# A change to a kernel

A Trainium2 kernel in raw Bass. Each change is traced through the code before it is run; then its result is given, and at the end why.

## The inputs

From the reference program:

~~~python
kernel_name = 'mk_metaformer_d1_conv_nchw256_0f2dba'
_drawn_inputs = setup_inputs
def setup_inputs(seed: int = 0):
    np.random.seed(seed)
    _w = jnp.asarray
    def _rec_inputs():
        import jax
        import jax.numpy as jnp
        _gk = jax.random.key(seed)
        x = -0.0009896 + 1 * jax.random.normal(jax.random.fold_in(_gk, 1), (2, 256, 56, 56), jnp.float32)
        return x
    x = _rec_inputs()
    def _L0_conv_setup():
        import jax, jax.numpy as jnp
        import numpy as np
        K = 7
        NH = 8
        def _window_start(L, k):
            i = jnp.arange(L)
            return jnp.clip(i - k // 2, 0, L - k)
        key = jax.random.key(seed)
        ks = jax.random.split(key, 5)
        B, C, H, W = (2, 256, 56, 56)
        return {'x': jax.random.normal(ks[0], (B, C, H, W), dtype=jnp.float32), 'w_qkv': jax.random.normal(ks[1], (3 * C, C), dtype=jnp.float32) * 0.02, 'b_qkv': jnp.zeros((3 * C,), dtype=jnp.float32), 'rpb': jax.random.normal(ks[2], (NH, 2 * K - 1, 2 * K - 1), dtype=jnp.float32) * 0.02, 'w_proj': jax.random.normal(ks[3], (C, C), dtype=jnp.float32) * 0.02, 'b_proj': jnp.zeros((C,), dtype=jnp.float32)}
    _L0_conv_all = _L0_conv_setup()
    _L0_conv_in = {k: v for k, v in _L0_conv_all.items() if k in ('w_qkv', 'b_qkv', 'rpb', 'w_proj', 'b_proj', )}
    del _L0_conv_all
    def _L0_ffn_setup():
        import jax, jax.numpy as jnp
        import numpy as np
        TOP_K = 2
        key = jax.random.key(seed)
        ks = jax.random.split(key, 4)
        B, L, D, H, E = (8, 4096, 256, 1024, 8)
        s = 0.02
        return {'x': jax.random.normal(ks[0], (B, L, D), jnp.float32), 'Wg': jax.random.normal(ks[1], (D, E), jnp.float32) * s, 'bg': jnp.zeros((E,), jnp.float32), 'W1': jax.random.normal(ks[2], (E, D, H), jnp.float32) * s, 'b1': jnp.zeros((E, H), jnp.float32), 'W2': jax.random.normal(ks[3], (E, H, D), jnp.float32) * s, 'b2': jnp.zeros((E, D), jnp.float32)}
    _L0_ffn_all = _L0_ffn_setup()
    _L0_ffn_in = {k: v for k, v in _L0_ffn_all.items() if k in ('Wg', 'bg', 'W1', 'b1', 'W2', 'b2', )}
    del _L0_ffn_all
    return {
        "x": x,
        "L0_conv_w_qkv": _L0_conv_in["w_qkv"],
        "L0_conv_b_qkv": _L0_conv_in["b_qkv"],
        "L0_conv_rpb": _L0_conv_in["rpb"],
        "L0_conv_w_proj": _L0_conv_in["w_proj"],
        "L0_conv_b_proj": _L0_conv_in["b_proj"],
        "L0_ffn_Wg": _L0_ffn_in["Wg"],
        "L0_ffn_bg": _L0_ffn_in["bg"],
        "L0_ffn_W1": _L0_ffn_in["W1"],
        "L0_ffn_b1": _L0_ffn_in["b1"],
        "L0_ffn_W2": _L0_ffn_in["W2"],
        "L0_ffn_b2": _L0_ffn_in["b2"],
    }
def setup_inputs(seed=0):
    import zlib
    import numpy as np
    out = dict(_drawn_inputs(seed))
    spreads = {'L0_conv_b_qkv': (0.0, 0.1),
     'L0_conv_b_proj': (0.0, 0.1),
     'L0_ffn_bg': (0.0, 0.1),
     'L0_ffn_b1': (0.0, 0.307),
     'L0_ffn_b2': (0.0, 0.1)}
    factors = {'L0_conv_w_qkv': 3.096, 'L0_conv_rpb': 28.237}
    for name, (base, spread) in spreads.items():
        noise = np.random.default_rng([zlib.crc32(name.encode()), seed]).standard_normal(out[name].shape)
        drawn = base * np.exp(spread * noise) if base else spread * noise
        out[name] = jnp.asarray(drawn.astype(out[name].dtype))
    for name, factor in factors.items():
        out[name] = (out[name] * factor).astype(out[name].dtype)
    return out
~~~

## The kernel

This version passes the check below. Parts that the changes do not touch are left out, as marked.

~~~python
import math
import concourse.bass as bass
from concourse import mybir
from contextlib import ExitStack
F32 = mybir.dt.float32
F16 = mybir.dt.float16
BF16 = mybir.dt.bfloat16
I32 = mybir.dt.int32
U32 = mybir.dt.uint32
ALU = mybir.AluOpType
ACT = mybir.ActivationFunctionType
AX = mybir.AxisListType
B, C, H, W = 2, 256, 56, 56
TOKENS = B * H * W
KC = C // 128
# ... lines 16 to 18 left out
TQ = QR * QC
QT = 112
HP = NH // 2
VW = 4 * HD + 2
VROW = HP * VW
KR, KCOL = QR + WIN - 1, QC + WIN - 1
KEYS = KR * KCOL
BANDS = H // QR
COLS = W // QC
BAND = QR * W
GROUPS = TOKENS // BAND
TPG = BAND // QT
TILES = TOKENS // QT
KC_ROWS = KR // 2
CK = KC_ROWS * KCOL
MODC = 24
NEG = -30000.0
BIAS_R, BIAS_C = KR + HALF * 2, KCOL + HALF * 2
PAD_R, PAD_C = BIAS_R + QR - 1, BIAS_C + QC - 1
# ... lines 38 to 49 stand in the diff
GPS, XS_RING = 4, 4
STEPS_C = (TOKENS // 128 + GPS - 1) // GPS
LAST_G = TOKENS // 128 - GPS * (STEPS_C - 1)
WSCALE = 64.0
EW = KC * FH
WCH = EW // 2
MAXT = (TOKENS + ST - 1) // ST
def row_offset(r):
    return 0 if r == 0 else (-2 * HALF if r == BANDS - 1 else -HALF)
def key_col(t):
    return min(max(QC * t - HALF, 0), W - KCOL)
def split_on_act(act, w_in, hi):
    act.activation(hi, w_in, ACT.Copy, scale=WSCALE)
    return act.activation(w_in, w_in, ACT.Copy, scale=WSCALE)
def stage_a(nc, x, wqkv, bqk, bv, rpb, w1, ident, rpb_pad, rpb_cols, qk_hi, qk_lo, v_rows, bias, w1s):
    with ExitStack() as c:
        def sb(name, shape, dt):
            return c.enter_context(nc.sbuf_tensor(name, shape, dt))
        def sem(name):
            return c.enter_context(nc.semaphore(name))
        id_a = sb("a_ident", [128, 128], F32)
        w_f = sb("a_w", [128, KC, 3 * C], F32)
        w_hi = sb("a_w_hi", [128, KC, 3 * C], F16)
        w_lo = sb("a_w_lo", [128, KC, 3 * C], F16)
# ... lines 74 to 76 left out
        xg = sb("a_x", [QT, 2, TPG, C], F32)
# ... lines 78 to 82 left out
        xt_hi = sb("a_xt_hi", [128, 2, KC, BAND], F16)
        xt_lo = sb("a_xt_lo", [128, 2, KC, BAND], F16)
        o_hi = sb("a_o_hi", [128, 2, 4, BAND], F16)
        o_lo = sb("a_o_lo", [128, 2, 4, BAND], F16)
        v_f = sb("a_v_f", [QT, 2, TPG, C], F32)
        v_sb = sb("a_v", [QT, 2, TPG * HP, VW], F16)
        w1_in = sb("a_w1_in", [128, 2, WCH], F32)
        pad = sb("a_pad", [NH, PAD_R, PAD_C], F32)
        ps_t = c.enter_context(nc.psum_tensor("a_ps_t", [128, KC, 512], F32))
        ps_q = c.enter_context(nc.psum_tensor("a_ps_q", [128, 4, 512], F32))
        ps_v = c.enter_context(nc.psum_tensor("a_ps_v", [128, 2, 512], F32))
# ... lines 94 to 128 left out
        def w1_part(n, e, s):
            return w1s[:, bass.ds(e, 1), n, s * WCH:(s + 1) * WCH].rearrange("p a n -> p (a n)")
        with nc.Block() as block:
            @block.sync
            def _(sp):
                def load(s, tok):
                    sp.dma_start(xg[:, s], x[bass.ds(tok, BAND), :].rearrange("(t p) c -> p t c", p=QT)
                                 ).then_inc(x_in[s], 16)
                def load_w1(s, e):
                    sp.dma_start(w1_in[:, s], w1[:, bass.ds(e, 1), s * WCH:(s + 1) * WCH
                                                 ].rearrange("p a n -> p (a n)")).then_inc(w1_ld[s], 16)
                def step(s, tok, e, left):
                    if left >= 1:
                        sp.wait_ge(x_used, s + 1)
                    if left >= 3:
                        load(1 - s, tok + 3 * BAND)
                    sp.wait_ge(w1_free, s + 1)
                    if e is not None:
                        load_w1(s, e)
                    sp.wait_ge(qk_out, s + 1)
                    sp.dma_start(qk_hi[:, :, bass.ds(tok, BAND)], o_hi[:, s]).then_inc(stored_hi[s], 16)
                    sp.dma_start(qk_lo[:, :, bass.ds(tok, BAND)], o_lo[:, s]).then_inc(stored_lo[s], 16)
                    sp.wait_ge(v_out, s + 1)
                    sp.dma_start(v_rows[bass.ds(tok, BAND), :].rearrange("(t p) c -> p t c", p=QT),
                                 v_sb[:, s].rearrange("p (t h) d -> p t (h d)", t=TPG)).then_inc(stored_v[s], 16)
                load(0, 0)
# ... lines 155 to 157 left out
                sp.dma_start(b_v[:, :], bv.to_broadcast([QT, C])).then_inc(consts, 16)
                load(1, BAND)
# ... lines 160 to 163 left out
                load(0, 2 * BAND)
# ... lines 165 to 168 left out
                with sp.Fori(0, GROUPS // 2 - 2) as i:
# ... lines 170 to 180 left out
            def _(dve):
# ... lines 182 to 186 left out
                def normalise(s):
                    dve.wait_ge(x_in[s], 16)
                    dve.sem_inc(x_in[s], -16)
                    for t in range(TPG):
                        last = dve.bn_stats(st6[:, s, t, :], xg[:, s, t, :])
# ... lines 192 to 196 left out
                def scale(s):
# ... lines 198 to 202 left out
                    for t in range(TPG):
                        last = dve.tensor_scalar(xn[:, s, t, :], xg[:, s, t, :], st2[:, s, t, 0:1], rs[:, s, t:t + 1],
                                                 ALU.subtract, ALU.mult)
# ... lines 206 to 210 left out
                def step(s, last):
# ... lines 212 to 215 left out
                    for m in range(4):
                        dve.wait_ge(qh_ok, m + 1)
                        b = b_qk[:, m:m + 1]
                        if m < 2:
                            for t in range(COLS):
                                low = dve.scalar_tensor_tensor(
# ... lines 222 to 224 left out
                                    ALU.add, ALU.subtract)
                        else:
                            low = dve.scalar_tensor_tensor(o_lo[:, s, m, :], ps_q[:, m, 0:BAND], b, o_hi[:, s, m, :],
                                                           ALU.add, ALU.subtract)
                        if m == 0 and not last:
                            scale(1 - s)
# ... lines 231 to 238 left out
                    for t in range(0, TPG, 2):
                        dve.wait_ge(v_ok, t // 2 + 1)
                        add = dve.tensor_tensor(v_f[:, s, t:t + 2, :],
                                                ps_v[0:QT, t // 2, :].rearrange("p (t c) -> p t c", t=2),
                                                b_v[:, :].rearrange("p (a c) -> p a c", a=1).to_broadcast([QT, 2, C]),
                                                ALU.add)
                        add.then_inc(vf_ok if t else v_read, 1)
# ... lines 246 to 248 left out
                dve.tensor_scalar(w_f[:, :, 0:C], w_f[:, :, 0:C], HD ** -0.5, None, ALU.mult).then_inc(scaled, 1)
                dve.tensor_scalar(b_qk[:, 0:2], b_qk[:, 0:2], HD ** -0.5, None, ALU.mult).then_inc(b_ok, 1)
                scale(0)
# ... lines 252 to 257 left out
                with dve.Fori(0, GROUPS // 2 - 1):
# ... lines 259 to 265 left out
            def _(act):
# ... lines 267 to 269 left out
                def roots(s):
                    act.wait_ge(var_ok, 1)
                    act.sem_inc(var_ok, -1)
                    act.activation(sd[:, s, :], st2[:, s, :, 1], ACT.Sqrt, bias=eps[:, :]).then_inc(sd_ok, 1)
# ... lines 274 to 281 left out
                def step(s, e, last):
# ... lines 283 to 286 left out
                    for m in range(4):
                        act.wait_ge(q_ok, m + 1)
                        act.activation(by_tile(o_hi, s, m), by_row(ps_q[:, m, 0:BAND]), ACT.Identity,
                                       bias=b_qk[:, m:m + 1]).then_inc(qh_ok, 1)
# ... lines 291 to 305 left out
                with act.Fori(0, GROUPS // 2 - 1) as i:
# ... lines 307 to 314 left out
            def _(pool):
# ... lines 316 to 335 left out
                for i in range(QR):
                    for h in range(2):
                        pool.dma_start(bias[h * TQ + i * QC:h * TQ + (i + 1) * QC],
                                       rpb_cols[:, h * HP:(h + 1) * HP, QR - 1 - i:QR - 1 - i + BIAS_R, :]
                                       ).then_inc(pad_in, 16)
                with pool.Fori(0, GROUPS // 2) as i:
# ... lines 342 to 350 left out
            def _(pe):
                pe.wait_ge(ident_in, 16)
                parts = ((w_hi, xt_hi), (w_hi, xt_lo), (w_lo, xt_hi))
                def transposes(s):
                    pe.wait_ge(xn_ok, 1)
                    pe.sem_inc(xn_ok, -1)
                    for k in range(KC):
# ... lines 358 to 361 left out
                def step(s, last):
                    pe.wait_ge(xt_ok, 1)
                    pe.sem_inc(xt_ok, -1)
                    for m in range(4):
                        for n in range(3 * KC):
                            (w, xx), k = parts[n % 3], n // 3
                            mm = pe.matmul(ps_q[:, m, 0:BAND], w[:, k, m * 128:(m + 1) * 128], xx[:, s, k, :],
                                           start=n == 0, stop=n == 3 * KC - 1)
                        mm.then_inc(q_ok, 1)
                    if not last:
                        transposes(1 - s)
                    for t in range(TPG):
                        if last and t % 2 == 0:
                            pe.wait_ge(v_read, GROUPS - 1 + t // 2)
                        for n in range(3 * KC):
                            (w, xx), k = parts[n % 3], n // 3
                            mm = pe.matmul(ps_v[0:QT, t // 2, (t % 2) * C:(t % 2 + 1) * C],
                                           xx[:, s, k, t * QT:(t + 1) * QT], w[:, k, 2 * C:3 * C],
                                           start=n == 0, stop=n == 3 * KC - 1)
                        if t % 2:
                            mm.then_inc(v_ok, 1)
                transposes(0)
                pe.wait_ge(w_ok, 1)
                with pe.Fori(0, GROUPS // 2 - 1):
# ... lines 386 to 389 left out
def stage_b(nc, qk_hi, qk_lo, v_rows, bias, q_mask, k_mask, ident16, attn):
    with ExitStack() as c:
        def sb(name, shape, dt):
            return c.enter_context(nc.sbuf_tensor(name, shape, dt))
        def sem(name):
            return c.enter_context(nc.semaphore(name))
# ... lines 396 to 398 left out
        id_b = sb("b_ident", [128, 128], F16)
        q_st1 = sb("b_q1", [128, 2, HP, 2, BAND], F16)
        q_st2 = sb("b_q2", [96, 2, HP, 2, BAND], F16)
        k_st1 = sb("b_k1", [128, 2, HP, KR * W], F16)
        k_st2 = sb("b_k2", [96, 2, HP, KR * W], F16)
        v_st = sb("b_v", [CK, COLS, 2, VROW], F16)
        s_sb = sb("b_s", [LANES, 4, K2], F32)
        p16 = sb("b_p16", [LANES, 4, 2 * K2 + 32], F16)
        pt_sb = sb("b_pt", [CK, 4, 8, LANES], F16)
# ... lines 408 to 410 left out
        ps_s = c.enter_context(nc.psum_tensor("b_ps_s", [128, 4, 512], F32))
        ps_p = c.enter_context(nc.psum_tensor("b_ps_p", [128, 2, 1024], F16))
# ... lines 413 to 444 left out
        def tile_of(j):
            return j // SPT if j is not None and j < STEPS and j % SPT == 0 else None
        with nc.Block() as block:
            @block.sync
            def _(sp):
# ... lines 450 to 454 left out
                def load_k(s, r0, rows):
                    for dst, row, h, src in rows:
# ... lines 457 to 518 left out
            def _(pe):
# ... lines 520 to 523 left out
                def scores(j):
# ... lines 525 to 528 left out
                    for u in range(2):
                        hp = 2 * (j % SPT) + u
                        for rows, q, k in ((128, q_st1, k_st1), (96, q_st2, k_st2)):
                            mm = pe.matmul(ps_s[:, j % 4, u * KEYS:(u + 1) * KEYS],
# ... lines 533 to 536 left out
                    mm.then_inc(s_ok, 1)
# ... lines 538 to 589 left out
            def _(dve):
# ... lines 591 to 603 left out
                def pair(off, first, last):
# ... lines 605 to 617 left out
                    def normalise(n):
# ... lines 619 to 621 left out
                        for h in range(2):
                            lanes = slice(h * TQ, (h + 1) * TQ)
                            done = dve.tensor_tensor(
# ... lines 625 to 657 left out
            def _(act):
                def exponential(j, u):
                    act.wait_ge(m_ok, 2 * j + u + 1)
                    p = s_sb[:, j % 4, u * KEYS:(u + 1) * KEYS]
                    act.activation(p, p, ACT.Exp, bias=neg_max[:, j % 4, u:u + 1], scale=-1.0).then_inc(p_ok, 1)
# ... lines 663 to 708 left out
def stage_c(nc, x, attn, wproj, bproj, wg, bg, ident, w2, consts, tri, tok_no, tiles, b1, b2, ident16, x1_out, slots_dram,
            spare, carry, w2s, keep):
    with ExitStack() as c:
        def sb(name, shape, dt):
            return c.enter_context(nc.sbuf_tensor(name, shape, dt))
        def sem(name):
            return c.enter_context(nc.semaphore(name))
# ... lines 716 to 732 left out
        at = sb("c_at", [128, KC, GPS * 128], F32)
        xt = sb("c_xt", [128, KC, GPS * 128], F32)
# ... lines 735 to 753 left out
        past = sb("c_past", [1, NT, E], F32)
        move = sb("c_move", [1, NT, E], F32)
        start = sb("c_start", [1, NT], F32)
        pad_no = sb("c_pad_no", [1, E], I32)
        expert_f = sb("c_expert_f", [1, NT], F32)
        ps_a = c.enter_context(nc.psum_tensor("c_ps_a", [128, KC, 512], F32))
        ps_p = c.enter_context(nc.psum_tensor("c_ps_p", [128, 2, 512], F32))
        ps_x = c.enter_context(nc.psum_tensor("c_ps_x", [128, KC, 512], F32))
# ... lines 762 to 765 left out
        xs16 = xs[:, :, :, :].bitcast(F16)
        xs_f = xs[:, :, :, :].bitcast(F32)
        at_expert = tc[0:1, 0:E + 1]
        tile_no = tc[0:1, E + 1:E + 1 + NT]
        full_at = tc[0:1, E + 1 + NT:E + 1 + NT + MAXT]
# ... lines 771 to 791 left out
        g_ok = sem("c_g_ok")
# ... lines 793 to 810 left out
        def w2_part(n, p):
            e, s = p // 2, p % 2
            return w2s[:, e, n, s * WCH:(s + 1) * WCH]
        parts = [list(range(2 * i, 2 * i + 2)) if i < 3 else [i + 3] for i in range(STEPS_C)]
        with nc.Block() as block:
            @block.sync
            def _(sp):
# ... lines 818 to 826 left out
                sp.dma_start(b_f[:, :], bproj.to_broadcast([128, C])).then_inc(b_ld, 16)
# ... lines 828 to 830 left out
                sp.dma_start(b_g[:, :], bg.to_broadcast([128, E])).then_inc(k_in, 16)
# ... lines 832 to 840 left out
                for i in range(STEPS_C):
# ... lines 842 to 852 left out
                    if i == 1:
                        sp.dma_start(keep["id"][:, :], ident16).then_inc(keep_in, 16)
                        sp.dma_start(keep["b1"][:, :], b1).then_inc(keep_in, 16)
                        sp.dma_start(keep["b2"][:, :, :].rearrange("p e c -> p (e c)"), b2.to_broadcast([128, E * C])
                                     ).then_inc(keep_in, 16)
                        sp.dma_start(x1_out[TOKENS:TOKENS + ST, :], x[0:ST, :]).then_inc(spare_in, 16)
                    if 2 <= i < 2 + SPARE // ST:
                        n = E * CAP + (i - 2) * ST
                        sp.dma_start(slots_dram[n:n + ST, :], spare).then_inc(spare_in, 16)
                sp.wait_ge(pad_ok, 1)
                for e in range(E // 2):
                    row = sp.value_load(pad_no[0:1, e:e + 1], min_val=0, max_val=ROWS - ST)
                    sp.dma_start(slots_dram[bass.ds(row, ST), :], spare).then_inc(pad_in, 16)
# ... lines 866 to 868 left out
                sp.wait_ge(spare_in, 16 * (SPARE // ST + 1))
                sp.wait_ge(pad_in, 16 * E)
            @block.tensor
            def _(pe):
                def turn(dst, src, n, done):
                    for k in range(KC):
                        for g in range(n):
                            last = pe.transpose(dst[:, k, g * 128:(g + 1) * 128], src[:, g, k * 128:(k + 1) * 128], id_c[:, :])
                    last.then_inc(done, 1)
                def turn_attention(i):
# ... lines 879 to 881 left out
                    turn(ps_a, a_sb[:, i % 2], groups(i), a_tr)
                def project(i):
# ... lines 884 to 886 left out
                    for g in range(groups(i)):
                        out = ps_p[:, g // 2, (g % 2) * C:(g % 2 + 1) * C]
                        pe.matmul(out, even[:, :], b_rows[:, :], start=True, stop=False)
                        for k in range(KC):
                            last = pe.matmul(out, at[:, k, g * 128:(g + 1) * 128], w_p[:, k, :], start=False, stop=k == KC - 1)
                    last.then_inc(p_ok, 1)
                def turn_xn(i):
# ... lines 894 to 896 left out
                    turn(ps_x, xn[:, i % 2], groups(i), x_tr)
# ... lines 898 to 909 left out
                def gate_logits(i):
# ... lines 911 to 913 left out
                    for g in range(groups(i)):
                        for k in range(KC):
                            last = pe.matmul(ps_g[:, g * E:(g + 1) * E], xt[:, k, g * 128:(g + 1) * 128], w_g[:, k, :],
                                             start=k == 0, stop=k == KC - 1)
                    last.then_inc(g_ok, 1)
# ... lines 919 to 935 left out
            def _(act):
# ... lines 937 to 941 left out
                def roots(i):
                    act.wait_ge(var_ok, i + 1)
                    n = groups(i)
                    act.activation(sd[:, i % 2, 0:n], st2[:, i % 2, 0:n, 1], ACT.Sqrt, bias=eps[:, :]).then_inc(sd_ok, 1)
                def normalise(i):
# ... lines 947 to 949 left out
                    for g in range(groups(i)):
                        last = act.activation(xn[:, i % 2, g, :], x1[:, i % 2, g, :], ACT.Identity,
                                              bias=shift[:, i % 2, g:g + 1], scale=rs[:, i % 2, g:g + 1])
# ... lines 953 to 959 left out
                def take_xn(i):
                    act.wait_ge(x_tr, i + 1)
                    n = groups(i) * 128
                    act.copy(xt[:, :, 0:n], ps_x[:, :, 0:n]).then_inc(xt_ok, 1)
                def high_w2(p):
                    act.wait_ge(w2_ld[p % 2], 16 * (p // 2 + 1))
                    act.activation(w2_part(0, p), w_in[:, p % 2], ACT.Copy, scale=WSCALE).then_inc(w2_hi, 1)
# ... lines 967 to 979 left out
                for e in range(E // 2, E):
                    row = act.value_load(pad_no[0:1, e:e + 1], min_val=0, max_val=ROWS - ST)
                    act.dma_start(slots_dram[bass.ds(row, ST), :], spare).then_inc(pad_in, 16)
            @block.gpsimd
            def _(pool):
                def send(i):
                    pool.wait_ge(lo_ok, i + 1)
                    pool.wait_ge(row_ok, i + 1)
                    s = i % XS_RING
                    for b in range(2 * groups(i)):
                        pool.indirect_dma_start(out=slots_dram, out_offset=bass.IndirectOffsetOnAxis(
                            ap=slot[:, s, b:b + 1], axis=0), in_=xs[:, s, b // 2, :], in_offset=None).then_inc(sent[s], 16)
                for i in range(STEPS_C):
                    send(i)
# ... lines 994 to 996 left out
            def _(dve):
# ... lines 998 to 1015 left out
                def residual(i):
# ... lines 1017 to 1022 left out
                    if n == GPS:
                        dve.tensor_tensor(x1[:, s].rearrange("p (b g) c -> p b (g c)", b=2), ps_p[:, :, :],
                                          x_sb[:, s].rearrange("p (b g) c -> p b (g c)", b=2), ALU.add).then_inc(add_ok, 1)
                    else:
                        dve.tensor_tensor(x1[:, s, 0, :], ps_p[:, 0, 0:C], x_sb[:, s, 0, :], ALU.add).then_inc(add_ok, 1)
# ... lines 1028 to 1034 left out
                def scales(i):
# ... lines 1036 to 1038 left out
                    dve.scalar_tensor_tensor(shift[:, s, 0:n], st2[:, s, 0:n, 0], -1.0, rs[:, s, 0:n], ALU.mult, ALU.mult
                                             ).then_inc(ab_ok, 1)
                def choose(i):
                    r, s, n = i % XS_RING, i % 2, groups(i)
                    dve.wait_ge(g_ok, i + 1)
                    if i >= XS_RING:
                        dve.wait_ge(sent[r], sent_before(i))
                    lg, top = xs_f[:, r, 0:n, TAIL + 1:TAIL + 1 + E], xs_f[:, r, 0:n, TAIL + 1 + E:ROW]
                    if n < GPS:
                        dve.memset(hot[:, s, 2 * n, :], 0.0)
                    link(dve.tensor_tensor(lg, ps_g[:, 0:n * E].rearrange("p (g e) -> p g e", g=n),
                                           b_g[:, :].rearrange("p (a e) -> p a e", a=1).to_broadcast([128, n, E]), ALU.add))
# ... lines 1051 to 1056 left out
                    dve.tensor_tensor(hot[:, s, 0:2 * n, :].rearrange("p (g k) e -> p g k e", k=2),
                                      iota.rearrange("p (a b e) -> p a b e", a=1, b=1).to_broadcast([128, n, 2, E]),
                                      top_i[:, 0:n, 0:2].rearrange("p g (k a) -> p g k a", a=1).to_broadcast([128, n, 2, E]),
                                      ALU.is_equal).then_inc(hot_ok, 1)
                def place(i):
                    r, s, n = i % XS_RING, i % 2, 2 * groups(i)
                    dve.wait_ge(rank_ok, i + 1)
                    dve.tensor_tensor(pos[:, 0:n, :], ps_r[:, 0:n * E].rearrange("p (b e) -> p b e", e=E),
                                      carry[:, :].rearrange("p (a e) -> p a e", a=1).to_broadcast([128, n, E]), ALU.add)
                    link(dve.tensor_copy(xs[:, r, 0:n // 2, TAIL], tok_sb[:, i * GPS:i * GPS + n // 2]))
                    dve.tensor_tensor(carry[:, :], ps_r[:, n * E:(n + 1) * E], carry[:, :], ALU.add).then_inc(pos_ok, 1)
                    link(dve.tensor_tensor(pos[:, 0:n, :], pos[:, 0:n, :], hot[:, s, 0:n, :], ALU.mult))
                    link(dve.tensor_reduce(row_f[:, 0:n], pos[:, 0:n, :], AX.X, ALU.add))
# ... lines 1070 to 1075 left out
                def low_w2(p):
                    dve.wait_ge(w2_hi, p + 1)
                    dve.scalar_tensor_tensor(w2_part(1, p), w_in[:, p % 2], WSCALE, w2_part(0, p), ALU.mult, ALU.subtract
                                             ).then_inc(w2_free, 1)
                def tables():
# ... lines 1081 to 1085 left out
                    link(dve.tensor_tensor(fill[:, :, :], cnt[:, :].rearrange("p (e a) -> p e a", a=1
                                                                              ).to_broadcast([1, E, MAXT]),
                                           full_at.rearrange("p (a n) -> p a n", a=1).to_broadcast([1, E, MAXT]), ALU.is_gt))
                    link(dve.tensor_reduce(n_t[:, :], fill[:, :, :], AX.X, ALU.add))
                    link(dve.tensor_tensor_scan(n_end[:, 1:E + 1], ones[:, :], n_t[:, :], 0.0, ALU.mult, ALU.add))
                    link(dve.scalar_tensor_tensor(first[:, :], n_end[:, :], -float(ST), at_expert, ALU.mult, ALU.add))
                    link(dve.tensor_tensor(past[:, :, :], tile_no.rearrange("p (t a) -> p t a", a=1).to_broadcast([1, NT, E]),
                                           n_end[:, 1:E + 1].rearrange("p (a e) -> p a e", a=1).to_broadcast([1, NT, E]),
                                           ALU.is_ge))
                    link(dve.tensor_reduce(expert_f[:, :], past[:, :, 0:E - 1], AX.X, ALU.add))
                    dve.tensor_copy(keep["tile_expert"][:, :], expert_f[:, :])
                    link(dve.tensor_tensor(jump[:, :], first[:, 1:E + 1], first[:, 0:E], ALU.subtract))
                    link(dve.tensor_tensor(move[:, :, :], past[:, :, :], jump[:, :].rearrange("p (a e) -> p a e", a=1
                                                                                            ).to_broadcast([1, NT, E]),
                                           ALU.mult))
                    link(dve.tensor_reduce(start[:, :], move[:, :, :], AX.X, ALU.add))
                    link(dve.scalar_tensor_tensor(keep["row_no"][:, :], tile_no, float(ST), start[:, :], ALU.mult, ALU.add))
# ... lines 1103 to 1117 left out
def tables():
    import numpy as np
    p = np.arange(128)[:, None]
    route = [np.arange(E)[None] + 0 * p, CAP * np.arange(E)[None] + 0 * p]
    tiles = [CAP * np.arange(E + 1), np.arange(NT), ST * np.arange(MAXT)]
    tri = np.zeros((128, 2, 128), np.float32)
    tri[:, 0, :] = p < np.arange(128)[None]
    tri[:, 1, :] = 1
    spare = np.zeros((ST, ROW), np.int32)
    spare[:, TAIL] = TOKENS + np.arange(ST)
    tok_no = 128 * np.arange(STEPS_C * GPS)[None] + p
    return (np.concatenate(route, 1).astype(np.float32), np.concatenate(tiles)[None].astype(np.float32), tri,
            spare, tok_no.astype(np.int32))
C_CONSTS = 2 * E
T_CONSTS = E + 1 + NT + MAXT
def stage_e(nc, slots_dram, out, w1s, w2s, keep):
    with ExitStack() as c:
        def sb(name, shape, dt):
            return c.enter_context(nc.sbuf_tensor(name, shape, dt))
# ... lines 1137 to 1149 stand in the diff
        gap = sb("e_gap", [128, U, 2, 2], F32)
        ex = sb("e_ex", [128, 2], F32)
        gate = sb("e_gate", [128, U, 2], F32)
        y_sb = sb("e_y", [128, 2, 2, C], F32)
# ... lines 1154 to 1159 stand in the diff
        xg_free = sem("e_xg_free")
        x_tr = sem("e_x_tr")
        xt_ok = sem("e_xt_ok")
        h_ok = sem("e_h_ok")
        g_ok = sem("e_g_ok")
        hi_ok = sem("e_hi_ok")
        gs_ok = sem("e_gs_ok")
        y_ok = sem("e_y_ok")
        yf_ok = sem("e_yf_ok")
        y_out = sem("e_y_out")
        y_free = sem("e_y_free")
        y_done = sem("e_y_done")
        gap_ok = sem("e_gap_ok")
        sum_ok = sem("e_sum_ok")
        pow_ok = sem("e_pow_ok")
        gate_ok = sem("e_gate_ok")
        with nc.Block() as block:
# ... lines 1177 to 1192 stand in the diff
                    pool.wait_ge(gap_ok, 1)
                    pool.sem_inc(gap_ok, -1)
                    pool.tensor_tensor(ex[:, :], gap[:, j, :, 0], gap[:, j, :, 1], ALU.add).then_inc(sum_ok, 1)
                    pool.wait_ge(sum_ok, 1)
                    pool.sem_inc(sum_ok, -1)
                    pool.tensor_tensor(ex[:, :], euler[:, :], ex[:, :], ALU.pow).then_inc(pow_ok, 1)
                    pool.wait_ge(pow_ok, 1)
                    pool.sem_inc(pow_ok, -1)
                    pool.tensor_scalar(ex[:, :], ex[:, :], 1.0, None, ALU.add).then_inc(sum_ok, 1)
                    pool.wait_ge(sum_ok, 1)
                    pool.sem_inc(sum_ok, -1)
# ... lines 1204 to 1226 stand in the diff
                pool.sem_inc(gate_ok, -1)
# ... lines 1228 to 1249 stand in the diff
                                                xg16[:, m % U, h, q * 128:(q + 1) * 128], id_e[:, :])
                    last.then_inc(x_tr, 1)
                def up(m, e, first):
                    s = m % 2
                    pe.wait_ge(xt_ok, 1)
                    pe.sem_inc(xt_ok, -1)
# ... lines 1256 to 1323 stand in the diff
                def split(s):
                    for hc in range(HC):
                        dve.wait_ge(g_ok, hc + 1)
                        dve.tensor_copy(g_hi[:, s, hc, :], gf[:, hc % 4, :]).then_inc(hi_ok, 1)
                        dve.wait_ge(hi_ok, hc + 1)
                        dve.tensor_tensor(g_lo[:, s, hc, :], gf[:, hc % 4, :], g_hi[:, s, hc, :], ALU.subtract
# ... lines 1330 to 1346 stand in the diff
                for j in range(U):
# ... lines 1348 to 1364 stand in the diff
def masks():
    import numpy as np
    q = np.zeros((32, QR, W), np.float16)
    for i in range(QR):
        q[i, i, :] = 1
    for w in range(W):
        q[QR + w % MODC, :, w] = 1
    k = np.full((3, 32, KR, W), NEG, np.float16)
    for cls, r in enumerate((0, 1, BANDS - 1)):
        r0 = QR * r + row_offset(r)
        for i in range(QR):
            s = min(max(QR * r + i - HALF, 0), H - WIN) - r0
            k[cls, i, s:s + WIN, :] = 0
    for w in range(W):
        a, b = col_windows(w)
        k[:, QR + w % MODC, :, a:b] = 0
    return q.reshape(32, QR, COLS, QC).transpose(0, 1, 3, 2).reshape(32, BAND), k.reshape(3, 32, KR * W)
def program(nc, t, out):
    def scratch(name, shape, dt):
        return nc.dram_tensor(name, shape, dt, kind="Internal").ap()
    qk_hi = scratch("qk_hi", [128, 4, TOKENS], F16)
    qk_lo = scratch("qk_lo", [128, 4, TOKENS], F16)
    v_rows = scratch("v_rows", [TOKENS, VROW], F16)
# ... lines 1388 to 1390 left out
    slots = scratch("slots", [ROWS, ROW], I32)
    with ExitStack() as c:
        w1s = c.enter_context(nc.sbuf_tensor("w1s", [128, E, 2, EW], F16))
        with nc.sbuf_tensor("bias", [2 * TQ, HP, BIAS_R, BIAS_C], F32) as bias:
            stage_a(nc, t["x"], t["wqkv"], t["bqk"], t["bv"], t["rpb"], t["w1"], t["ident"], rpb_pad, rpb_cols,
                    qk_hi, qk_lo, v_rows, bias, w1s)
            stage_b(nc, qk_hi, qk_lo, v_rows, bias, t["q_mask"], t["k_mask"], t["ident16"], attn)
        w2s = c.enter_context(nc.sbuf_tensor("w2s", [128, E, 2, EW], F16))
        carry = c.enter_context(nc.sbuf_tensor("carry", [128, E], F32))
        keep = {n: c.enter_context(nc.sbuf_tensor(f"keep_{n}", shape, dt)) for n, shape, dt in (
            ("id", [128, 128], F16), ("b1", [128, E * HC], F32), ("b2", [128, E, C], F32),
            ("tile_expert", [1, NT], I32), ("row_no", [1, NT], I32))}
        stage_c(nc, t["x"], attn, t["wproj"], t["bproj"], t["wg"], t["bg"], t["ident"], t["w2"], t["route"], t["tri"],
                t["tok_no"], t["tiles"], t["b1"], t["b2"], t["ident16"], out, slots, t["spare"], carry, w2s, keep)
        stage_e(nc, slots, out, w1s, w2s, keep)
def kernel(**inputs):
# ... lines 1407 to 1414 left out
    arrays = {
        "x": np.transpose(inputs["x"], (0, 2, 3, 1)).reshape(TOKENS, C),
        "wqkv": inputs["L0_conv_w_qkv"][order].T.reshape(KC, 128, 3 * C).transpose(1, 0, 2),
# ... lines 1418 to 1420 left out
        "wproj": inputs["L0_conv_w_proj"].T.reshape(KC, 128, C).transpose(1, 0, 2),
        "bproj": inputs["L0_conv_b_proj"].reshape(1, C),
        "wg": inputs["L0_ffn_Wg"].reshape(KC, 128, E).transpose(1, 0, 2),
        "bg": inputs["L0_ffn_bg"].reshape(1, E),
        "w1": inputs["L0_ffn_W1"].reshape(E, KC, 128, FH).transpose(2, 0, 1, 3).reshape(128, E, EW),
        "b1": inputs["L0_ffn_b1"].reshape(E * HC, 128).T,
        "w2": inputs["L0_ffn_W2"].reshape(E, HC, 128, C).transpose(2, 0, 1, 3).reshape(128, E, EW),
# ... lines 1428 to 1442 left out
    out = nc.dram_tensor("out", [TOKENS + ST, C], F32, kind="ExternalOutput").ap()
# ... lines 1444 to 1446 left out
~~~

## The check

Each version is built for the chip and then run in the instruction-level simulator with its race detector on. The run must end, and the outputs must be finite and agree with the reference within bounds. A version can fail by a data race, a semaphore race, a deadlock, NaN or inf, wrong values, a read of memory that it has not written, or a refusal by the build. The simulator fills memory that was never written with NaN and refuses most reads of bytes that still belong to an earlier tile. The race detector takes semaphore waits and drains, with what follows from them, as order. Queue order serves between TensorE's matmuls and transposes, except in the row-tile case below; on another engine it does not order a compute instruction's write after an earlier compute instruction's read, whatever the distance. It also counts as data races, when nothing orders them, two engines on one PSUM bank and 32-partition quadrant, reads included; two matmuls from different row tiles of one tiling mode into one bank and quadrant; and two Pool instructions in which different Q7 cores both read or both write the same 16 partitions, the cores being counted from each operand's start partition. A wait on an engine's compute instruction covers its earlier compute instructions. Most reads of SBUF or PSUM bytes last written under another tensor's name are refused, padding included.

## Change 1, to the kernel above

~~~diff
--- before.py
+++ after.py
@@ -38,12 +38,12 @@
 RPB = 2 * WIN - 1
 E, FH = 8, 1024
 HC = FH // 128
-ST = 256
+ST = 128
 CHOICES = 2 * TOKENS
-NT = (CHOICES + E * (ST - 1)) // ST
-SLOTS = NT * ST
+PAIRS = ((CHOICES + E * (ST - 1)) // ST + 1) // 2
+NT = 2 * PAIRS
 CAP = TOKENS + ST
-SPARE = 8 * ST
+SPARE = (NT - CHOICES // ST) * ST
 ROWS = E * CAP + SPARE
 TAIL = C
 ROW = TAIL + 1 + 2 * E
@@ -1137,13 +1137,15 @@
         def sem(name):
             return c.enter_context(nc.semaphore(name))
         U = 4
+        LOOPS = PAIRS // U - 1
+        PW = 2 * ST
         id_e, b1_sb, b2_sb = keep["id"], keep["b1"], keep["b2"]
         tile_expert, row_no = keep["tile_expert"], keep["row_no"]
         xg = sb("e_xg", [128, U, 2, ROW], I32)
         xt = sb("e_xt", [128, 2, 2, 4, 128], F16)
-        gf = sb("e_gf", [128, 4, ST], F32)
-        g_hi = sb("e_g_hi", [128, 2, HC, ST], F16)
-        g_lo = sb("e_g_lo", [128, 2, HC, ST], F16)
+        gf = sb("e_gf", [128, 4, PW], F32)
+        g_hi = sb("e_g_hi", [128, 2, HC, PW], F16)
+        g_lo = sb("e_g_lo", [128, 2, HC, PW], F16)
         y_f = sb("e_y_f", [128, 2, 2, C], F32)
         euler = sb("e_euler", [128, 2], F32)
         invert = sb("e_invert", [128, 2], F32)
@@ -1154,6 +1156,7 @@
         ps_x = c.enter_context(nc.psum_tensor("e_ps_x", [128, 2 * 4 * 128], F16))
         ps_h = c.enter_context(nc.psum_tensor("e_ps_h", [128, 4, 512], F32))
         ps_y = c.enter_context(nc.psum_tensor("e_ps_y", [128, 2, 512], F32))
+        ps_ends = [ps_y[:, h, 0:C] for h in range(2)], [ps_h[:, h, 0:C] for h in range(2)]
         xg16 = xg[:, :, :, :].bitcast(F16)
         xg_f = xg[:, :, :, :].bitcast(F32)
         xg_in = [sem(f"e_xg_in{i}") for i in range(U)]
@@ -1177,16 +1180,20 @@
             @block.sync
             def _(sp):
                 def load(j, n):
-                    row = sp.value_load(row_no[0:1, bass.ds(n, 1)], min_val=0, max_val=ROWS - ST)
-                    sp.dma_start(xg[:, j], slots_dram[bass.ds(row, ST), :].rearrange("(h p) c -> p h c", p=128)
-                                 ).then_inc(xg_in[j], 16)
+                    for h in range(2):
+                        row = sp.value_load(row_no[0:1, bass.ds(2 * n + h, 1)], min_val=0, max_val=ROWS - ST)
+                        sp.dma_start(xg[:, j, h], slots_dram[bass.ds(row, ST), :]).then_inc(xg_in[j], 16)
+                def again(j, n):
+                    sp.wait_ge(xg_free, 1)
+                    sp.sem_inc(xg_free, -1)
+                    load(j, n)
                 for j in range(U):
                     load(j, j)
-                with sp.Fori(0, NT // U - 1) as i:
+                with sp.Fori(0, LOOPS) as i:
                     for j in range(U):
-                        sp.wait_ge(xg_free, 1)
-                        sp.sem_inc(xg_free, -1)
-                        load(j, U * (i + 1) + j)
+                        again(j, U * (i + 1) + j)
+                for n in range(U * (LOOPS + 1), PAIRS):
+                    again(n % U, n)
             @block.gpsimd
             def _(pool):
                 def weigh(j):
@@ -1204,23 +1211,27 @@
                     pool.tensor_tensor(gate[:, j, :], ex[:, :], invert[:, :], ALU.pow).then_inc(gate_ok, 1)
                     pool.wait_ge(gate_ok, 1)
                     pool.sem_inc(gate_ok, -1)
-                def send(j, n):
+                def send(j, h, before):
                     s = j % 2
                     pool.wait_ge(yf_ok, 1)
                     pool.sem_inc(yf_ok, -1)
-                    if n is not None:
-                        pool.wait_ge(y_done, 32 * n)
-                        pool.sem_inc(xg_free, 1)
-                    for h in range(2):
-                        last = pool.tensor_scalar(y_sb[:, s, h, :], y_f[:, s, h, :], gate[:, j, h:h + 1], None, ALU.mult)
-                    last.then_inc(y_out, 1)
+                    pool.tensor_scalar(y_sb[:, s, h, :], y_f[:, s, h, :], gate[:, j, h:h + 1], None, ALU.mult
+                                       ).then_inc(y_out, 1)
                     pool.wait_ge(y_out, 1)
                     pool.sem_inc(y_out, -1)
+                    if before is not None:
+                        pool.wait_ge(y_done, before)
+                        if h == 0:
+                            pool.sem_inc(xg_free, 1)
                     pool.sem_inc(y_free, 1)
-                    for h in range(2):
-                        pool.indirect_dma_start(out=out, out_offset=bass.IndirectOffsetOnAxis(
-                            ap=xg[:, j, h, TAIL:TAIL + 1], axis=0), in_=y_sb[:, s, h, :], in_offset=None,
-                            compute_op=ALU.add).then_inc(y_done, 16)
+                    pool.indirect_dma_start(out=out, out_offset=bass.IndirectOffsetOnAxis(
+                        ap=xg[:, j, h, TAIL:TAIL + 1], axis=0), in_=y_sb[:, s, h, :], in_offset=None,
+                        compute_op=ALU.add).then_inc(y_done, 16)
+                def both(j, n, begins, weighs):
+                    send(j, 0, None if begins else 32 * n)
+                    if weighs:
+                        weigh((j + 2) % U)
+                    send(j, 1, 32 * n + 16)
                 pool.memset(euler[:, :], math.e)
                 pool.memset(invert[:, :], -1.0).then_inc(gate_ok, 1)
                 pool.wait_ge(gate_ok, 1)
@@ -1228,22 +1239,18 @@
                 weigh(0)
                 weigh(1)
                 for j in range(U):
-                    weigh((j + 2) % U)
-                    send(j, j if j else None)
-                with pool.Fori(1, NT // U - 1) as i:
+                    both(j, j, j == 0, True)
+                with pool.Fori(1, LOOPS) as i:
                     for j in range(U):
-                        weigh((j + 2) % U)
-                        send(j, U * i + j)
-                for j in range(U):
-                    if j + 2 < U:
-                        weigh(j + 2)
-                    send(j, NT - U + j)
-                pool.wait_ge(y_done, 32 * NT)
+                        both(j, U * i + j, False, True)
+                for n in range(U * LOOPS, PAIRS):
+                    both(n % U, n, False, n + 2 < PAIRS)
+                pool.wait_ge(y_done, 32 * PAIRS)
             @block.tensor
             def _(pe):
                 def turn(m):
-                    pe.wait_ge(xg_in[m % U], 16)
-                    pe.sem_inc(xg_in[m % U], -16)
+                    pe.wait_ge(xg_in[m % U], 32)
+                    pe.sem_inc(xg_in[m % U], -32)
                     for h in range(2):
                         for q in range(4):
                             last = pe.transpose(ps_x[:, (4 * h + q) * 128:(4 * h + q + 1) * 128],
@@ -1256,68 +1263,77 @@
                     for hc in range(HC):
                         if not first or hc >= 4:
                             pe.wait_ge(gs_ok, hc - 3 + (0 if first else HC))
-                        n = 0
-                        for k in range(KC):
-                            for w, p in ((0, 0), (0, 1), (1, 0)):
-                                a = k * FH + hc * 128
-                                mm = pe.matmul(ps_h[:, hc % 4, 0:ST],
-                                               w1s[:, bass.ds(e, 1), w, a:a + 128].rearrange("p a n -> p (a n)"),
-                                               xt[:, s, :, 2 * p + k, :], start=n == 0, stop=n == 3 * KC - 1)
-                                n += 1
+                        for h in range(2):
+                            n = 0
+                            for k in range(KC):
+                                for w, p in ((0, 0), (0, 1), (1, 0)):
+                                    a = k * FH + hc * 128
+                                    mm = pe.matmul(ps_h[:, hc % 4, h * ST:(h + 1) * ST],
+                                                   w1s[:, bass.ds(e[h], 1), w, a:a + 128].rearrange("p a n -> p (a n)"),
+                                                   xt[:, s, h, 2 * p + k, :], start=n == 0, stop=n == 3 * KC - 1)
+                                    n += 1
                         mm.then_inc(h_ok, 1)
                     if not first:
                         pe.sem_inc(gs_ok, -HC)
-                def down(m, e):
+                def down(m, e, last=False):
                     s = m % 2
                     for h in range(2):
                         n = 0
                         for hc in range(HC):
                             for g, w in ((g_hi, 0), (g_hi, 1), (g_lo, 0)):
                                 a = hc * C
-                                mm = pe.matmul(ps_y[:, s, h * C:(h + 1) * C], g[:, s, hc, h * 128:(h + 1) * 128],
-                                               w2s[:, bass.ds(e, 1), w, a:a + C].rearrange("p a n -> p (a n)"),
+                                mm = pe.matmul(ps_ends[last][h], g[:, s, hc, h * 128:(h + 1) * 128],
+                                               w2s[:, bass.ds(e[h], 1), w, a:a + C].rearrange("p a n -> p (a n)"),
                                                start=n == 0, stop=n == 3 * HC - 1)
                                 n += 1
-                    mm.then_inc(y_ok, 1)
-                def expert(n):
-                    return pe.value_load(tile_expert[0:1, bass.ds(n, 1)], min_val=0, max_val=E - 1)
+                        mm.then_inc(y_ok, 1)
+                def experts(n):
+                    return [pe.value_load(tile_expert[0:1, bass.ds(2 * n + h, 1)], min_val=0, max_val=E - 1)
+                            for h in range(2)]
+                def round_(j, n):
+                    after, now = experts(n + 1), experts(n)
+                    up(j + 1, after, False)
+                    turn(j + 2)
+                    down(j, now)
                 turn(0)
-                up(0, expert(0), True)
+                up(0, experts(0), True)
                 turn(1)
-                with pe.Fori(0, NT // U - 1) as i:
+                with pe.Fori(0, LOOPS) as i:
                     for j in range(U):
-                        up(j + 1, expert(U * i + j + 1), False)
-                        turn(j + 2)
-                        down(j, expert(U * i + j))
-                for j in range(U):
-                    n = NT - U + j
-                    if j + 1 < U:
-                        up(j + 1, expert(n + 1), False)
+                        round_(j, U * i + j)
+                for n in range(U * LOOPS, PAIRS):
+                    if n + 2 < PAIRS:
+                        round_(n, n)
+                    elif n + 1 < PAIRS:
+                        after, now = experts(n + 1), experts(n)
+                        up(n + 1, after, False)
+                        down(n, now)
                     else:
                         pe.wait_ge(gs_ok, HC)
-                    if j + 2 < U:
-                        turn(j + 2)
-                    down(j, expert(n))
+                        down(n, experts(n), True)
             @block.scalar
             def _(act):
-                with act.Fori(0, NT // 2) as i:
-                    for j in range(2):
-                        e = act.value_load(tile_expert[0:1, bass.ds(2 * i + j, 1)], min_val=0, max_val=E - 1)
-                        for hc in range(HC):
-                            act.wait_ge(h_ok, j * HC + hc + 1)
-                            act.activation(gf[:, hc % 4, :], ps_h[:, hc % 4, 0:ST], ACT.Gelu,
-                                           bias=b1_sb[:, bass.ds(e * HC + hc, 1)], scale=1.0 / WSCALE).then_inc(g_ok, 1)
-                    act.sem_inc(h_ok, -2 * HC)
+                for n in range(PAIRS):
+                    e = [act.value_load(tile_expert[0:1, 2 * n + h:2 * n + h + 1], min_val=0, max_val=E - 1)
+                         for h in range(2)]
+                    for hc in range(HC):
+                        act.wait_ge(h_ok, n * HC + hc + 1)
+                        for h in range(2):
+                            last = act.activation(gf[:, hc % 4, h * ST:(h + 1) * ST], ps_h[:, hc % 4, h * ST:(h + 1) * ST],
+                                                  ACT.Gelu, bias=b1_sb[:, bass.ds(e[h] * HC + hc, 1)], scale=1.0 / WSCALE)
+                        last.then_inc(g_ok, 1)
             @block.vector
             def _(dve):
+                def expert(n, h):
+                    return dve.value_load(tile_expert[0:1, bass.ds(2 * n + h, 1)], min_val=0, max_val=E - 1)
                 def take_x(m, n):
                     j, s = m % U, m % 2
-                    e = dve.value_load(tile_expert[0:1, bass.ds(n, 1)], min_val=0, max_val=E - 1)
                     dve.wait_ge(x_tr, 1)
                     dve.sem_inc(x_tr, -1)
                     dve.tensor_copy(xt[:, s].rearrange("p h q n -> p (h q n)").bitcast(I32), ps_x[:, :].bitcast(I32)
                                     ).then_inc(xt_ok, 1)
                     for h in range(2):
+                        e = expert(n, h)
                         last = dve.tensor_scalar(gap[:, j, h, :], xg_f[:, j, h, TAIL + 1 + E:TAIL + 3 + E],
                                                  xg_f[:, j, h, bass.ds(e + (TAIL + 1), 1)], 80.0, ALU.subtract, ALU.min)
                     last.then_inc(gap_ok, 1)
@@ -1330,17 +1346,18 @@
                                           ).then_inc(gs_ok, 1)
                     dve.sem_inc(g_ok, -HC)
                     dve.sem_inc(hi_ok, -HC)
-                def take_y(j, n, begins):
+                def take_y(j, n, begins, last=False):
                     s = j % 2
-                    e = dve.value_load(tile_expert[0:1, bass.ds(n, 1)], min_val=0, max_val=E - 1)
-                    dve.wait_ge(y_ok, 1)
-                    dve.sem_inc(y_ok, -1)
-                    if not begins:
-                        dve.wait_ge(y_free, 1)
-                        dve.sem_inc(y_free, -1)
-                    dve.scalar_tensor_tensor(y_f[:, s], ps_y[:, s, :].rearrange("p (h c) -> p h c", h=2),
-                                             1.0 / WSCALE, b2_sb[:, bass.ds(e, 1), :].to_broadcast([128, 2, C]),
-                                             ALU.mult, ALU.add).then_inc(yf_ok, 1)
+                    for h in range(2):
+                        e = expert(n, h)
+                        dve.wait_ge(y_ok, 1)
+                        dve.sem_inc(y_ok, -1)
+                        if not begins:
+                            dve.wait_ge(y_free, 1)
+                            dve.sem_inc(y_free, -1)
+                        dve.scalar_tensor_tensor(y_f[:, s, h, :], ps_ends[last][h], 1.0 / WSCALE,
+                                                 b2_sb[:, bass.ds(e, 1), :].rearrange("p a c -> p (a c)"),
+                                                 ALU.mult, ALU.add).then_inc(yf_ok, 1)
                 take_x(0, 0)
                 split(0)
                 take_x(1, 1)
@@ -1348,17 +1365,17 @@
                     split(1 - j % 2)
                     take_x(j + 2, j + 2)
                     take_y(j, j, j < 2)
-                with dve.Fori(1, NT // U - 1) as i:
+                with dve.Fori(1, LOOPS) as i:
                     for j in range(U):
                         split(1 - j % 2)
                         take_x(j + 2, U * i + j + 2)
                         take_y(j, U * i + j, False)
-                for j in range(U):
-                    if j + 1 < U:
-                        split(1 - j % 2)
-                    if j + 2 < U:
-                        take_x(j + 2, NT - U + j + 2)
-                    take_y(j, NT - U + j, False)
+                for n in range(U * LOOPS, PAIRS):
+                    if n + 1 < PAIRS:
+                        split(1 - n % 2)
+                    if n + 2 < PAIRS:
+                        take_x(n + 2, n + 2)
+                    take_y(n, n, False, n + 1 == PAIRS)
 def col_windows(q):
     s = min(max(q - HALF, 0), W - WIN)
     return s, s + WIN
~~~

### Trace

1. Hunks in order.
- Constants: ST 256→128, PAIRS, NT, SPARE and `CAP` change, with them MAXT, T_CONSTS, `spare`, and `past`, `move`, `fill`, `start`.
- Stage E sizes: `gf`, `g_hi`, `g_lo` take PW=256; `ps_ends` names `ps_y` banks 0/1 or `ps_h` banks 0/1.
- SP: two loads per slot on `xg_in[j]`, plus a tail.
- Pool: `send` per half, with `y_done`, `xg_free` moved.
- PE: `up`, `down`, `turn` work on pairs.
- ACT: unrolled, with `h_ok` never lowered.
- DVE: `take_x` and `take_y` use an expert per half.

2. Numbers. TOKENS=6272 and CHOICES=12544. (12544+8·127)//128=105, so PAIRS=106//2=53 and NT=106. SPARE=(106-98)·128=1024, CAP=6400, ROWS=52224, MAXT=49. LOOPS=53//4-1=12. Used tiles are at most 105, so they fit in 106. They are at least 98, so at most 8 spare tiles are read.

3. Are all rows that a tile reads written? A tile past the end gets `row_no` = ST·t + E·CAP − ST·n_end, hence offset at most 7·128 past E·CAP. The SP loop `if 2 <= i < 2 + SPARE // ST` writes eight blocks of 128 there, with STEPS_C=13. An expert with c rows is read to at most c+127, and the `pad_no` DMA writes c..c+127, within CAP. The wait `16 * (SPARE // ST + 1)` is 144 = 8 blocks plus the `x1_out` spare rows. Every row has a writer.

4. Space in stage C. `past` and `move` grow 1600 B each, `fill` 768, `tc` 296, and four [1,NT] tensors 200 each: 5064 B. The visible large tensors are w1s and w2s 131072, keep about 9.5 KB, `xs` 17472, four double buffers of 8192 each, `at`+`xt` 8192 and `w_in` 8192. With constants and tables the estimate is near 223 KB. The same estimate for the passing version is near 218 KB, already above 208 KiB (212992), so either an inferred size or the assumed limit is off. Against 224 KiB (229376) there is room. Declarations are left out, so the total stays unformed and some risk remains. Stage E tensors keep their sizes.

5. Loads. Each `load` adds 16 twice to `xg_in[j]`; PE waits 32 and subtracts 32. Can a partial count pass? 32 is the full count of both, and the next pair into this slot waits for `xg_free`. SP covers n=0..3, 4..51, and tail `range(52, 53)`: 53 pairs. It takes 49 `xg_free`; Pool gives one for each n=1..52, enough. Pool gives it in `send(j, 0, 32*n)` after `y_done` ≥ 32n, so pair n-1's scatters are complete, and the PE and DVE reads of that slot precede through y_ok and yf_ok.

6. Scatters. The halves of a pair may belong to different experts and name one token. Is the second accumulate ordered? Half 0 waits 32n and half 1 waits 32n+16, so exactly one accumulate is in flight; the Trainium skill on DMA demands such a wait for accumulates. Only tile 0 has no wait. Inside one DMA the tokens of one expert are distinct, and pad rows are TOKENS+0..127. The end waits 32·53=1696.

7. `y_sb[s,h]` is written before the `y_done` wait of its own send. For tile T the preceding send waited 16(T-1), so tiles to T-2 are complete; the slot's former user is T-4. That reuse is covered.

8. `y_f` and `y_free`. DVE takes pairs 0 and 1 with no wait: four halves in four slots. Half T≥4 takes increment T-3, given by send T-4 after `y_out`. Same slot, right order. `yf_ok` can run ahead of Pool, but its increments come from one engine in order, so the k-th wait is met by the k-th.

9. `weigh` sits between halves. Pool does weigh 0 and 1, then weigh n+2 for n=0..50: all 53. Could a cycle arise? DVE does take_x(n+2) before take_y(n), and Pool send(n,0) precedes weigh(n+2), so gap is ready by then. take_y(n) needs only sends of pairs up to n-1. `gap[0]` rewritten by take_x(4): turn(4) needs the slot reloaded, hence send(1,0), which follows weigh(0). `gate[(n+2)%4]` was last read by send n-2, already waited through `y_out`. No cycle and no overwrite.

10. `ps_y` is now bank h for every pair, with no alternation. Does down(m-1) overtake take_y(m-2)? Before down(m-1), PE runs up(m), whose hc=4 waits gs_ok ≥ 9 after m-1 subtractions of 8: absolute 8m+1, the first increment of DVE's split of pair m. DVE order is take_y(m-2), then that split. So m=2: absolute 17, split 2, after take_y(0). m=30 is alike. A middle round reads bank 0 while PE fills bank 1, which are different banks.

11. Final trip. down(52) waits only gs_ok ≥ 8, i.e. split 52 complete, and DVE runs split 52 before take_y(51). `ps_y` would be unguarded, but `last` selects `ps_h` banks 0 and 1. Their ACT readers (hc 4, 5) preceded g_ok and thus split 52. take_y(52, last) reads the same list. down(51) comes after up(52), which needs split 52's first result, after take_y(50). Even the end is ordered.

12. `g_hi[:, s]` for pair m is rewritten after take_y(m-2), which waited for both y_ok increments, the second sitting on the last matmul of down(m-2). Two y_ok per pair match two waits; 106 against 106.

13. `up`: `xt[:, s, h, 2p+k, :]` is [128,128], output 128 columns at h·128 in one bank. The second half's start clears bits of a finished group, not data. h_ok follows half 1. ACT waits n·8+hc+1, up to 424. Its two activations share g_ok on the last, which covers the earlier. gf reuse is gated because PE waited gs before the matmul.

14. Indices. PE: up(0), rounds 0..47, 48, 49, 50, then n=51 with up(52), then n=52. turn covers 0, 1, 2..52. DVE: take_x 0, 1, 2..52 and split 0..52; tail parity `1 - n % 2` equals that of n+1. b2 slice rearranged to [128,256] matches y_f. Operand types for Pool tensor_scalar and DVE reading one PSUM input are legal.

15. ACT now makes 106 unrolled value_loads, and PE about 36. Whether the builder recycles registers is not in the printed lines; the passing PE already held over a dozen such loads. SLOTS is removed and no printed line uses it.

16. Weighing. No ordering, count or row fault was found. The riskiest new access is PE writing single-buffered `ps_y`, closed by `pe.wait_ge(gs_ok, hc - 3 + (0 if first else HC))` and, at the end, by `ps_ends[last]`. Remaining doubt is stage C space and registers. The forecast is a pass.

Verdict before the run: it passes the check (chance of passing: 82 in 100).

### Result

The version passed the check. It also gave the right result on a Trainium2 chip.

## Why change 1 passed

A near version failed with a data race:

~~~text
PsumBankConflict: PSUM bank conflict (core 0): PE WRITE(e_ps_y) and the earlier DVE READ(e_ps_y) both use PSUM bank 5, partitions 0-31, and nothing orders them: the earlier instruction is DVE instruction #3238 and engine PE is only synchronized with DVE instructions through #3237.
[cut]
~~~

From that version to this one (the hunks that bear on the fault; one other is left out):

~~~diff
--- before.py
+++ after.py
@@ -1157,4 +1157,5 @@
         ps_h = c.enter_context(nc.psum_tensor("e_ps_h", [128, 4, 512], F32))
         ps_y = c.enter_context(nc.psum_tensor("e_ps_y", [128, 2, 512], F32))
+        ps_ends = [ps_y[:, h, 0:C] for h in range(2)], [ps_h[:, h, 0:C] for h in range(2)]
         xg16 = xg[:, :, :, :].bitcast(F16)
         xg_f = xg[:, :, :, :].bitcast(F32)
@@ -1275,5 +1276,5 @@
                     if not first:
                         pe.sem_inc(gs_ok, -HC)
-                def down(m, e):
+                def down(m, e, last=False):
                     s = m % 2
                     for h in range(2):
@@ -1282,5 +1283,5 @@
                             for g, w in ((g_hi, 0), (g_hi, 1), (g_lo, 0)):
                                 a = hc * C
-                                mm = pe.matmul(ps_y[:, h, 0:C], g[:, s, hc, h * 128:(h + 1) * 128],
+                                mm = pe.matmul(ps_ends[last][h], g[:, s, hc, h * 128:(h + 1) * 128],
                                                w2s[:, bass.ds(e[h], 1), w, a:a + C].rearrange("p a n -> p (a n)"),
                                                start=n == 0, stop=n == 3 * HC - 1)
@@ -1310,5 +1311,5 @@
                     else:
                         pe.wait_ge(gs_ok, HC)
-                        down(n, experts(n))
+                        down(n, experts(n), True)
             @block.scalar
             def _(act):
@@ -1346,5 +1347,5 @@
                     dve.sem_inc(g_ok, -HC)
                     dve.sem_inc(hi_ok, -HC)
-                def take_y(j, n, begins):
+                def take_y(j, n, begins, last=False):
                     s = j % 2
                     for h in range(2):
@@ -1355,5 +1356,5 @@
                             dve.wait_ge(y_free, 1)
                             dve.sem_inc(y_free, -1)
-                        dve.scalar_tensor_tensor(y_f[:, s, h, :], ps_y[:, h, 0:C], 1.0 / WSCALE,
+                        dve.scalar_tensor_tensor(y_f[:, s, h, :], ps_ends[last][h], 1.0 / WSCALE,
                                                  b2_sb[:, bass.ds(e, 1), :].rearrange("p a c -> p (a c)"),
                                                  ALU.mult, ALU.add).then_inc(yf_ok, 1)
@@ -1375,5 +1376,5 @@
                     if n + 2 < PAIRS:
                         take_x(n + 2, n + 2)
-                    take_y(n, n, False)
+                    take_y(n, n, False, n + 1 == PAIRS)
 def col_windows(q):
     s = min(max(q - HALF, 0), W - WIN)
~~~

It could most easily have broken at the last pair. `ps_y[:, h, 0:C]` now serves every pair but the last. In the middle, `down(m-1)` follows `up(m)`, whose wait `hc - 3 + (0 if first else HC)` at hc=4 means absolute `gs_ok` count 8m+1. That is the first result of DVE's split of pair m, and DVE issues it after both halves of `take_y` for pair m-2.

Pair 52 has no following `up`. PE waits only `pe.wait_ge(gs_ok, HC)`, absolute 424, the end of split 52. DVE issues `take_y` of pair 51 after that split, so nothing orders its reads before PE's last writes. `down(n, experts(n), True)` avoids this by selecting the `ps_h` banks through `ps_ends[last][h]`. Their ACT readers feed `g_ok`, which split 52 awaited.

The near version wrote `ps_y[:, h, 0:C]` there. One bank for `e_ps_x` and four for `e_ps_h` make bank 5 half 0 of `e_ps_y`. DVE #3238 is likely the half-0 read for pair 51, just past PE's knowledge through #3237. The rule, two engines on one bank and quadrant, stands in the message and on the PSUM page. The moved `y_free` increment has no message of its own; its effect alone is not run.

The trace in hindsight. Steps 10 and 11 decided it: the middle is held by absolute count 8m+1, the end only by `ps_ends[last]`. Step 11 named the exact gap that the near version hit. The opening of step 10, that `ps_y` is bank h for every pair, is too wide: pair 52 uses `ps_h`, as step 11 says. The counts recompute: 53 pairs, 49 reloads against 52 `xg_free`, 424 for `h_ok`, 1696 for `y_done`, 5064 B growth, 36 PE value loads. Step 4's total rested on left-out declarations and step 15 on unseen builder behaviour. The build settles both doubts: stage C fits, and the 106 unrolled ACT loads are accepted.

To carry over. When a PSUM double buffer becomes single and its reuse is guarded only through the next iteration's work, check the last iteration separately. Compare the count its writer waits for with where the reader engine issues the previous read.
